# A change to a kernel

A Trainium2 kernel in raw Bass. Each change is traced through the code before it is run; then its result is given, and at the end why.

## The inputs

From the reference program:

~~~python
kernel_name = 'mk_conv_preact_d2_conv_nchw64_ce596e'
_drawn_inputs = setup_inputs
def setup_inputs(seed: int = 0):
    np.random.seed(seed)
    _w = jnp.asarray
    def _rec_inputs():
        import jax
        import jax.numpy as jnp
        _gk = jax.random.key(seed)
        x = 1.508e-05 + 1 * jax.random.normal(jax.random.fold_in(_gk, 1), (16, 64, 256, 256), jnp.float32)
        return x
    x = _rec_inputs()
    def _L0_conv_setup():
        import jax, jax.numpy as jnp
        import numpy as np
        from jax import lax
        EPS = 1e-08
        def _depthwise_sobel(x):
            c = x.shape[1]
            kx = jnp.array([[-1.0, 0.0, 1.0], [-2.0, 0.0, 2.0], [-1.0, 0.0, 1.0]], dtype=x.dtype)
            ky = jnp.array([[1.0, 2.0, 1.0], [0.0, 0.0, 0.0], [-1.0, -2.0, -1.0]], dtype=x.dtype)
            wx = jnp.tile(kx[None, None], (c, 1, 1, 1))
            wy = jnp.tile(ky[None, None], (c, 1, 1, 1))
            dn = lax.conv_dimension_numbers(x.shape, wx.shape, ('NCHW', 'OIHW', 'NCHW'))
            gx = lax.conv_general_dilated(x, wx, window_strides=(1, 1), padding='SAME', dimension_numbers=dn, feature_group_count=c)
            gy = lax.conv_general_dilated(x, wy, window_strides=(1, 1), padding='SAME', dimension_numbers=dn, feature_group_count=c)
            return jnp.sqrt(gx * gx + gy * gy + EPS)
        key = jax.random.key(seed)
        x = jax.random.normal(key, (16, 64, 256, 256), dtype=jnp.float32)
        return {'x': x}
    _L0_conv_all = _L0_conv_setup()
    _L0_conv_in = {k: v for k, v in _L0_conv_all.items() if k in ()}
    del _L0_conv_all
    def _L1_conv_setup():
        import jax, jax.numpy as jnp
        import numpy as np
        NC = 64
        B, H, W = (32, 128, 128)
        key = jax.random.key(seed)
        kx, = jax.random.split(key, 1)
        x = jax.random.normal(kx, (B, NC, H, W), dtype=jnp.float32)
        exp_param = jnp.eye(NC, dtype=jnp.float32)[:, :, None, None]
        bias = jnp.zeros((NC, 1, 1), dtype=jnp.float32)
        return {'x': x, 'exp_param': exp_param, 'bias': bias}
    _L1_conv_all = _L1_conv_setup()
    _L1_conv_in = {k: v for k, v in _L1_conv_all.items() if k in ('exp_param', 'bias', )}
    del _L1_conv_all
    return {
        "x": x,
        "L1_conv_exp_param": _L1_conv_in["exp_param"],
        "L1_conv_bias": _L1_conv_in["bias"],
    }
def setup_inputs(seed=0):
    import zlib
    import numpy as np
    out = dict(_drawn_inputs(seed))
    spreads = {'L1_conv_bias': (0.0, 0.419)}
    factors = {}
    for name, (base, spread) in spreads.items():
        noise = np.random.default_rng([zlib.crc32(name.encode()), seed]).standard_normal(out[name].shape)
        drawn = base * np.exp(spread * noise) if base else spread * noise
        out[name] = jnp.asarray(drawn.astype(out[name].dtype))
    for name, factor in factors.items():
        out[name] = (out[name] * factor).astype(out[name].dtype)
    return out
~~~

## The kernel

This version passes the check below.

~~~python
from contextlib import ExitStack
import concourse.bass as bass
from concourse import mybir
F32 = mybir.dt.float32
ALU = mybir.AluOpType
ACT = mybir.ActivationFunctionType
P = 128
ROWS = 4
BANK = 512
STAT = 6
GN_EPS = 1e-5
SOBEL_EPS = 1e-8
LOG_SHIFT = 0.1
def build(nc, x, exp_param, bias, eye, neg_eye, group_mean, out):
    IMAGES, C, H, W = x.shape
    HALF = H // 2
    N = ROWS * W
    CH = HALF // ROWS
    PAIRS = CH // 2
    GROUP = 4
    BN = N // BANK
    BROWS = BANK // W
    LATE = 12
    EARLY = CH - LATE
    BOXED = EARLY - 2
    LAG = LATE + 2
    SHARE = 192
    MINE = N - SHARE
    WARM_A, WARM_Y, WARM_B = 3, 6, 3
    assert 2 * C == P and HALF % (2 * ROWS) == 0 and BANK % W == 0 and EARLY % 4 == 0 and LATE % GROUP == 0
    x_dram = x.rearrange("b c (h r) w -> b h c (r w)", h=2)
    out_dram = out.rearrange("b c (h r) w -> b h c (r w)", h=2)
    with ExitStack() as ctx:
        def sb(name, shape):
            return ctx.enter_context(nc.sbuf_tensor(name, shape, F32))
        def ps(name):
            return [ctx.enter_context(nc.psum_tensor(f"{name}{u}", [P, N], F32)) for u in range(4)]
        def sem(name):
            return ctx.enter_context(nc.semaphore(name))
        image = sb("image", [P, (HALF + 2) * W])
        pair_sum = sb("pair_sum", [P, 2, ROWS, W + 2])
        box = sb("box", [P, 2 * ROWS, W + 1])
        work = [sb(f"work{i}", [P, N])[:] for i in range(2)]
        top_box = sb("top_box", [P, 1, W + 1])
        late = sb("late", [P, LATE * N])
        plus = sb("plus", [P, P])
        minus = sb("minus", [P, P])
        grp = sb("grp", [P, P])
        mix = sb("mix", [P, P])
        bias_sb = sb("bias_sb", [P, 1])
        eps_sobel = sb("eps_sobel", [P, 1])
        eps_gn = sb("eps_gn", [P, 1])
        shift = sb("shift", [P, 1])
        bn = sb("bn", [P, CH * BN * STAT])
        aggr = sb("aggr", [P, 2])
        gx = sb("gx", [P, 2])
        sx = sb("sx", [P, 4])
        y_sum = sb("y_sum", [P, CH])
        y_sq = sb("y_sq", [P, CH])
        ry = sb("ry", [P, 2])
        my = sb("my", [P, 2])
        gy = sb("gy", [P, 2])
        sy = sb("sy", [P, 5])
        log_var = sb("log_var", [P, 1])
        scale_y = sb("scale_y", [P, 1])
        psum = ps("psum")
        mix_psum = psum[2:]
        p_buf = logs = work
        top_pair = work[1][:, 0:W + 2].rearrange("p (r w) -> p r w", r=1)
        box_flat = box.rearrange("p r w -> p (r w)")
        pair_flat = pair_sum.rearrange("p u r w -> p u (r w)")
        exps = [pair_flat[:, u, 0:N] for u in range(2)]
        const_in = sem("const_in")
        const_set = sem("const_set")
        mix_zero = sem("mix_zero")
        halo_in = sem("halo_in")
        chunk_in = [sem("chunk_in0"), sem("chunk_in1")]
        late_loaded = sem("late_loaded")
        boxed_loaded = sem("boxed_loaded")
        boxed_in = sem("boxed_in")
        late_in = sem("late_in")
        chunk_out = [sem("chunk_out0"), sem("chunk_out1")]
        FIRST_IN = [(EARLY // GROUP + 1) // 2 * 32, EARLY // GROUP // 2 * 32]
        PAIR_IN = [EARLY // 4 * 32, (EARLY // 4 - 1) * 32]
        PAIR_OUT = CH // 4 * 32
        bn_done = sem("bn_done")
        x_stat = sem("x_stat")
        x_grouped = sem("x_grouped")
        padded = sem("padded")
        pairs_done = sem("pairs_done")
        top_done = sem("top_done")
        box_done = sem("box_done")
        carry_used = sem("carry_used")
        p_ready = sem("p_ready")
        q_ready = sem("q_ready")
        p_squared = sem("p_squared")
        q_squared = sem("q_squared")
        summed = sem("summed")
        pe_summed = sem("pe_summed")
        rooted = sem("rooted")
        y_ready = sem("y_ready")
        y_squared = sem("y_squared")
        y_stat = sem("y_stat")
        y_grouped = sem("y_grouped")
        y_scaled = sem("y_scaled")
        clamped = sem("clamped")
        logged = sem("logged")
        mixed = sem("mixed")
        exped = sem("exped")
        final = sem("final")
        dve_final = sem("dve_final")
        PADS = 5
        CONSTS = 7
        LATE_IN = LATE // 2 * 16
        LATE_LOADED = LATE // GROUP * 32
        X_STATS = 8
        Y_STATS = 7
        def rows(k, n=N, ahead=0):
            return image[:, bass.ds(k * N + (1 + ahead) * W, n)]
        def rows3(k, ahead=0):
            return rows(k, ahead=ahead).rearrange("p (r w) -> p r w", w=W)
        def first_loads():
            late = [(k, late_in, 8 * (k - EARLY)) for k in range(EARLY, CH, GROUP)]
            early = [(k, chunk_in[k // GROUP % 2], 32 * (k // GROUP // 2)) for k in range(0, EARLY, GROUP)]
            order = []
            while early or late:
                order.append(late.pop(0) if late and len(early) <= 2 * len(late) - 2 or not early else early.pop(0))
            return order
        block = ctx.enter_context(nc.Block())
        @block.sync
        def _(sp):
            def load(n, k, dst, count, signal):
                for h in range(2):
                    sp.dma_start(dst[h * C:(h + 1) * C, :],
                                 x_dram[bass.ds(n, 1), h, :, bass.ds(k * N, count * N)].rearrange("b c f -> (b c) f")
                                 ).then_inc(signal, 16)
            def place(k, count=1):
                return image[:, bass.ds(k * N + W, count * N)]
            def halos(n):
                sp.dma_start(image[C:P, 0:W],
                             x_dram[bass.ds(n, 1), 0, :, (HALF - 1) * W:HALF * W].rearrange("b c f -> (b c) f")
                             ).then_inc(halo_in, 16)
                sp.dma_start(image[0:C, (HALF + 1) * W:(HALF + 2) * W],
                             x_dram[bass.ds(n, 1), 1, :, 0:W].rearrange("b c f -> (b c) f")
                             ).then_inc(halo_in, 16)
            def store(n, pair, v):
                sp.wait_ge(final, n * CH + 2 * pair + 2)
                sp.wait_ge(dve_final, n * CH + 2 * pair + 2)
                for h in range(2):
                    sp.dma_start(out_dram[bass.ds(n, 1), h, :, bass.ds(pair * (2 * N), 2 * N)].rearrange("b c f -> (b c) f"),
                                 image[h * C:(h + 1) * C, bass.ds(pair * (2 * N) + W, 2 * N)]).then_inc(chunk_out[v], 16)
            def stored(n, quad, v):
                sp.wait_ge(chunk_out[v], n * PAIR_OUT + 32 * quad + 32)
            for k, signal, landed in first_loads():
                if landed > 0:
                    sp.wait_ge(signal, landed)
                load(0, k, place(k, GROUP), GROUP, signal)
            halos(0)
            for dst, src in ((plus[:], eye), (minus[:], neg_eye), (grp[:], group_mean)):
                sp.dma_start(dst, src).then_inc(const_in, 16)
            sp.wait_ge(mix_zero, 1)
            for h in range(2):
                sp.dma_start(mix[h * C:(h + 1) * C, h * C:(h + 1) * C],
                             exp_param.rearrange("i j a b -> i (j a b)")).then_inc(const_in, 16)
                sp.dma_start(bias_sb[h * C:(h + 1) * C, :],
                             bias.rearrange("c a b -> c (a b)")).then_inc(const_in, 16)
            with sp.Fori(0, IMAGES - 1) as n:
                sp.wait_ge(late_in, n * LATE_IN + LATE_IN)
                for g in range(LATE // GROUP):
                    load(n + 1, EARLY + g * GROUP, late[:, g * GROUP * N:(g + 1) * GROUP * N], GROUP, late_loaded)
                sp.wait_ge(pairs_done, n * CH + CH)
                halos(n + 1)
                sp.wait_ge(q_ready, n * CH + CH)
                sp.wait_ge(p_ready, n * CH + CH)
                load(n + 1, BOXED, box_flat[:, 0:2 * N], 2, boxed_loaded)
                store(n, 0, 0)
                store(n, 1, 1)
                def replace(pair, quad, v):
                    stored(n, quad, v)
                    sp.wait_ge(chunk_in[v], n * PAIR_IN[v] + (32 * quad + FIRST_IN[v]))
                    load(n + 1, 2 * pair, place(2 * pair, 2), 2, chunk_in[v])
                    store(n, pair + 2, v)
                with sp.Fori(0, EARLY // 4 - 1) as t:
                    for v in range(2):
                        replace(2 * t + v, t, v)
                replace(EARLY // 2 - 2, EARLY // 4 - 1, 0)
                stored(n, EARLY // 4 - 1, 1)
                sp.wait_ge(boxed_loaded, n * 32 + 32)
                sp.dma_start(place(BOXED, 2), box_flat[:, 0:2 * N]).then_inc(boxed_in, 16)
                store(n, EARLY // 2 + 1, 1)
                for pair in range(EARLY // 2, PAIRS):
                    stored(n, pair // 2, pair % 2)
                    sp.wait_ge(late_loaded, n * LATE_LOADED + LATE_LOADED)
                    sp.dma_start(place(2 * pair, 2), late[:, (2 * pair - EARLY) * N:(2 * pair - EARLY + 2) * N]
                                 ).then_inc(late_in, 16)
                    if pair + 2 < PAIRS:
                        store(n, pair + 2, pair % 2)
            last = IMAGES - 1
            with sp.Fori(0, PAIRS // 2) as t:
                for v in range(2):
                    store(last, 2 * t + v, v)
            for v in range(2):
                stored(last, CH // 4 - 1, v)
        @block.gpsimd
        def _(pool):
            nc.gpsimd.memset(mix[:], 0.0).then_inc(mix_zero, 1)
            for t, v in ((eps_sobel, SOBEL_EPS), (eps_gn, GN_EPS), (shift, LOG_SHIFT)):
                nc.gpsimd.memset(t[:], v).then_inc(const_set, 1)
            def pair_rows(n, k, u):
                if not (isinstance(k, int) and k < 2):
                    pool.wait_ge(box_done, n * CH + k - 1)
                nc.gpsimd.tensor_tensor(pair_sum[:, u, :, 1:W + 1], rows3(k), rows3(k, ahead=1),
                                        ALU.add).then_inc(pairs_done, 1)
            def finish(n, k, u):
                pool.wait_ge(exped, n * CH + k + 1)
                nc.gpsimd.tensor_tensor(rows(k, MINE), exps[u][:, 0:MINE], rows(k, MINE), ALU.add).then_inc(final, 1)
            def rest_of_pairs(n):
                with pool.Fori(0, EARLY // 2 - 2) as t:
                    for u in range(2):
                        pair_rows(n, 2 * t + 2 + u, u)
                pair_rows(n, EARLY - 2, 0)
                pool.wait_ge(late_in, n * LATE_IN + LATE_IN)
                pair_rows(n, EARLY - 1, 1)
                with pool.Fori(0, LATE // 2 - 1) as t:
                    for u in range(2):
                        pair_rows(n, 2 * t + EARLY + u, u)
                pair_rows(n, CH - 2, 0)
                pool.wait_ge(padded, n * PADS + PADS)
                pool.wait_ge(halo_in, n * 32 + 32)
                pair_rows(n, CH - 1, 1)
            pool.wait_ge(bn_done, CH)
            pair_rows(0, 0, 0)
            pair_rows(0, 1, 1)
            with pool.Fori(0, IMAGES - 1) as n:
                rest_of_pairs(n)
                with pool.Fori(0, PAIRS - 1) as t:
                    for u in range(2):
                        finish(n, 2 * t + u, u)
                pool.wait_ge(bn_done, n * CH + CH + LAG + 3)
                finish(n, CH - 2, 0)
                pool.wait_ge(final, n * CH + CH - 1)
                pool.wait_ge(dve_final, n * CH + CH - 1)
                pair_rows(n + 1, 0, 0)
                finish(n, CH - 1, 1)
                pool.wait_ge(final, n * CH + CH)
                pool.wait_ge(dve_final, n * CH + CH)
                pair_rows(n + 1, 1, 1)
            rest_of_pairs(IMAGES - 1)
            with pool.Fori(0, PAIRS) as t:
                for u in range(2):
                    finish(IMAGES - 1, 2 * t + u, u)
        @block.vector
        def _(dve):
            v = nc.vector
            def chunk_stats(k, tile, at):
                for b in range(BN):
                    i = v.bn_stats(bn[:, bass.ds(k * (BN * STAT) + b * STAT, STAT)], tile[:, bass.ds(at + b * BANK, BANK)])
                i.then_inc(bn_done, 1)
            def x_aggregate(n):
                s = n * X_STATS
                dve.wait_ge(bn_done, n * CH + CH)
                v.memset(sx[:, 2:3], 0.0)
                v.bn_aggr(aggr[:], bn[:]).then_inc(x_stat, 1)
                dve.wait_ge(x_stat, s + 1)
                v.scalar_tensor_tensor(out=aggr[:, 1:2], in0=aggr[:, 0:1], scalar=aggr[:, 0:1], in1=aggr[:, 1:2],
                                       op0=ALU.mult, op1=ALU.add).then_inc(x_stat, 1)
            def x_group(n):
                s = n * X_STATS
                dve.wait_ge(x_grouped, n + 1)
                v.tensor_copy(gx[:], psum[0][:, 0:2]).then_inc(x_stat, 1)
                dve.wait_ge(x_stat, s + 3)
                v.tensor_scalar(sx[:, 0:1], gx[:, 0:1], 2.0, None, ALU.mult).then_inc(x_stat, 1)
                v.tensor_scalar(sx[:, 1:2], gx[:, 0:1], bias_sb[:, 0:1], -1.0, ALU.add, ALU.mult)
                v.tensor_scalar(sx[:, 2:3], gx[:, 0:1], gx[:, 0:1], None, ALU.mult).then_inc(x_stat, 1)
                dve.wait_ge(x_stat, s + 5)
                v.tensor_tensor(sx[:, 2:3], gx[:, 1:2], sx[:, 2:3], ALU.subtract).then_inc(x_stat, 1)
                dve.wait_ge(x_stat, s + 6)
                v.tensor_scalar(sx[:, 3:4], sx[:, 2:3], GN_EPS, 0.5, ALU.add, ALU.mult).then_inc(x_stat, 1)
                dve.wait_ge(x_stat, s + 7)
                v.reciprocal(sx[:, 3:4], sx[:, 3:4]).then_inc(x_stat, 1)
            def top(n):
                dve.wait_ge(halo_in, n * 32 + 32)
                dve.wait_ge(padded, n * PADS + PADS - 1)
                v.tensor_tensor(top_pair[:, 0, 1:W + 1], image[:, 0:W], image[:, W:2 * W], ALU.add).then_inc(top_done, 1)
                dve.wait_ge(top_done, 2 * n + 1)
                v.tensor_tensor(top_box[:, 0], top_pair[:, 0, 0:W + 1], top_pair[:, 0, 1:W + 2],
                                ALU.add).then_inc(top_done, 1)
            def boxes(n, k, u):
                dve.wait_ge(pairs_done, n * CH + k + 1)
                if isinstance(k, int) and k == 1:
                    dve.wait_ge(padded, n * PADS + PADS)
                if not (isinstance(k, int) and k < 2):
                    dve.wait_ge(carry_used, n * CH + k)
                    dve.wait_ge(p_ready, n * CH + k)
                v.tensor_tensor(box[:, u * ROWS:(u + 1) * ROWS], pair_sum[:, u, :, 0:W + 1], pair_sum[:, u, :, 1:W + 2],
                                ALU.add).then_inc(box_done, 1)
            def p_difference(n, k, u):
                dve.wait_ge(box_done, n * CH + k + 1)
                if isinstance(k, int) and k == 0:
                    dve.wait_ge(top_done, 2 * n + 2)
                if not (isinstance(k, int) and k < 2):
                    dve.wait_ge(summed, n * CH + k - 1)
                    dve.wait_ge(pe_summed, n * CH + k - 1)
                dst = p_buf[u].rearrange("p (r w) -> p r w", w=W)
                if u == 0:
                    above = top_box if isinstance(k, int) and k == 0 else box[:, 2 * ROWS - 1:2 * ROWS]
                    v.tensor_tensor(dst[:, 0:1], above[:, :, 1:W + 1], box[:, 0:1, 0:W], ALU.subtract)
                    v.tensor_tensor(dst[:, 1:ROWS], box[:, 0:ROWS - 1, 1:W + 1], box[:, 1:ROWS, 0:W],
                                    ALU.subtract).then_inc(p_ready, 1)
                else:
                    v.tensor_tensor(dst, box[:, ROWS - 1:2 * ROWS - 1, 1:W + 1], box[:, ROWS:2 * ROWS, 0:W],
                                    ALU.subtract).then_inc(p_ready, 1)
            def add_squares(n, k, z):
                dve.wait_ge(q_squared, n * CH + k + 1)
                v.tensor_tensor(psum[z][:, 0:BANK], psum[z][:, 0:BANK], p_buf[z % 2][:, 0:BANK], ALU.add).then_inc(summed, 1)
            def add_root(n, k, z):
                dve.wait_ge(rooted, n * CH + k + 1)
                v.scalar_tensor_tensor(out=rows(k), in0=psum[z][:], scalar=bias_sb[:, 0:1], in1=rows(k), op0=ALU.add,
                                       op1=ALU.add, accum_out=y_sum[:, bass.ds(k, 1)]).then_inc(y_ready, 1)
            def phase_a(n):
                top(n)
                for k in range(4):
                    boxes(n, k, k % 2)
                    if k == 3:
                        add_root(n, 0, 0)
                    p_difference(n, k, k % 2)
                    if k > 0:
                        add_squares(n, k - 1, k - 1)
                with dve.Fori(0, CH // 4 - 1) as t:
                    for j in range(4):
                        k = 4 * t + 4 + j
                        boxes(n, k, j % 2)
                        add_root(n, k - 3, (j + 1) % 4)
                        p_difference(n, k, j % 2)
                        add_squares(n, k - 1, (j + 3) % 4)
                add_root(n, CH - 3, 1)
                add_squares(n, CH - 1, 3)
                add_root(n, CH - 2, 2)
                add_root(n, CH - 1, 3)
            def y_stats(n, between):
                s = n * Y_STATS
                dve.wait_ge(y_ready, n * CH + CH)
                v.reduce_sum(ry[:, 0:1], y_sum[:], mybir.AxisListType.X).then_inc(y_stat, 1)
                between(0)
                dve.wait_ge(y_squared, n * CH + CH)
                v.reduce_sum(ry[:, 1:2], y_sq[:], mybir.AxisListType.X).then_inc(y_stat, 1)
                dve.wait_ge(y_stat, s + 2)
                v.tensor_scalar(my[:, 0:1], ry[:, 0:1], 1.0 / (HALF * W), bias_sb[:, 0:1], ALU.mult, ALU.subtract)
                v.tensor_scalar(my[:, 1:2], ry[:, 1:2], 1.0 / (HALF * W), None, ALU.mult).then_inc(y_stat, 1)
                dve.wait_ge(y_grouped, n + 1)
                v.tensor_tensor(sy[:, 0:1], psum[0][:, 0:1], gx[:, 0:1], ALU.subtract).then_inc(y_stat, 1)
                v.tensor_copy(gy[:], psum[0][:, 0:2])
                v.tensor_scalar(sy[:, 4:5], psum[0][:, 0:1], bias_sb[:, 0:1], None, ALU.add).then_inc(y_stat, 1)
                dve.wait_ge(y_stat, s + 5)
                v.tensor_tensor(sy[:, 1:2], sy[:, 0:1], sy[:, 0:1], ALU.mult).then_inc(y_stat, 1)
                dve.wait_ge(y_stat, s + 6)
                v.tensor_tensor(sy[:, 2:3], gy[:, 1:2], sy[:, 1:2], ALU.subtract).then_inc(y_stat, 1)
            def clamp(n, k, u):
                if not (isinstance(k, int) and k < 2):
                    dve.wait_ge(mixed, n * CH + k - 1)
                v.tensor_scalar(logs[u], rows(k), sy[:, 4:5], sy[:, 4:5], ALU.max, ALU.subtract).then_inc(clamped, 1)
            def finish_share(n, k, u):
                dve.wait_ge(exped, n * CH + k + 1)
                v.tensor_tensor(rows(k, N)[:, MINE:N], exps[u][:, MINE:N], rows(k, N)[:, MINE:N], ALU.add).then_inc(dve_final, 1)
            def phase_b(n, more):
                def late_stats(j):
                    if more:
                        if j == 0:
                            dve.wait_ge(late_loaded, n * LATE_LOADED + LATE_LOADED)
                        if j == LATE:
                            dve.wait_ge(boxed_loaded, n * 32 + 32)
                        if j < LATE:
                            chunk_stats(EARLY + j, late, j * N)
                        else:
                            chunk_stats(BOXED + j - LATE, box_flat, (j - LATE) * N)
                y_stats(n, late_stats)
                clamp(n, 0, 0)
                clamp(n, 1, 1)
                late_stats(1)
                for k in range(2, LAG):
                    clamp(n, k, k % 2)
                    late_stats(k)
                    finish_share(n, k - 2, k % 2)
                def early_stats(k, quad, v, odd):
                    if more:
                        if not odd:
                            dve.wait_ge(chunk_in[v], n * PAIR_IN[v] + (32 * quad + FIRST_IN[v] + 32))
                        chunk_stats(k, image, k * N + W)
                with dve.Fori(0, (CH - LAG - 2) // 4) as t:
                    for j in range(4):
                        clamp(n, 4 * t + j + LAG, j % 2)
                        early_stats(4 * t + j, t, j // 2, j % 2)
                        finish_share(n, 4 * t + j + LAG - 2, j % 2)
                for k in range(CH - 2, CH):
                    clamp(n, k, k % 2)
                    finish_share(n, k - 2, k % 2)
                early_stats(CH - 2 - LAG, (CH - 2 - LAG) // 4, (CH - 2 - LAG) // 2 % 2, 0)
                finish_share(n, CH - 2, 0)
                early_stats(CH - 1 - LAG, (CH - 1 - LAG) // 4, (CH - 1 - LAG) // 2 % 2, 1)
                if more:
                    x_aggregate(n + 1)
                finish_share(n, CH - 1, 1)
                if more:
                    x_group(n + 1)
                    dve.wait_ge(boxed_in, n * 16 + 16)
            for first, signal, landed in first_loads():
                dve.wait_ge(signal, landed + 32)
                for k in range(first, first + GROUP):
                    chunk_stats(k, image, k * N + W)
            dve.wait_ge(const_in, 16 * CONSTS)
            x_aggregate(0)
            x_group(0)
            with dve.Fori(0, IMAGES - 1) as n:
                phase_a(n)
                phase_b(n, True)
            phase_a(IMAGES - 1)
            phase_b(IMAGES - 1, False)
        @block.scalar
        def _(act):
            a = nc.scalar
            def pad(n, first):
                act.wait_ge(x_stat, n * X_STATS + 4)
                a.copy(image[0:C, 0:W], gx[0:C, 0:1].broadcast_to([C, W])).then_inc(padded, 1)
                a.copy(image[C:P, (HALF + 1) * W:(HALF + 2) * W], gx[C:P, 0:1].broadcast_to([C, W])).then_inc(padded, 1)
                a.copy(top_pair[:, 0, 0:W + 2:W + 1], sx[:, 0:1].broadcast_to([P, 2])).then_inc(padded, 1)
                for u in range(2):
                    if not first:
                        act.wait_ge(final, n * CH - 1 + u)
                        act.wait_ge(dve_final, n * CH - 1 + u)
                    a.copy(pair_flat[:, u, 0:ROWS * (W + 2)].rearrange("p (r w) -> p r w", w=W + 2)[:, :, 0:W + 2:W + 1],
                           sx[:, 0:1].broadcast_to([P, 2 * ROWS]).rearrange("p (r c) -> p r c", c=2)).then_inc(padded, 1)
                    if u == 0:
                        a.preload_act_table_set("sqrt_and_others")
            def square_p(n, k, u):
                act.wait_ge(p_ready, n * CH + k + 1)
                a.activation(p_buf[u], p_buf[u], ACT.Square).then_inc(p_squared, 1)
            def square_q(n, k, z):
                act.wait_ge(q_ready, n * CH + k + 1)
                a.activation(psum[z][:], psum[z][:], ACT.Square).then_inc(q_squared, 1)
            def root(n, k, z):
                act.wait_ge(summed, n * CH + k + 1)
                act.wait_ge(pe_summed, n * CH + k + 1)
                a.activation(psum[z][:], psum[z][:], ACT.Sqrt, bias=eps_sobel[:, 0:1], scale=sx[:, 3:4]).then_inc(rooted, 1)
            def square_y(n, k, z):
                act.wait_ge(y_ready, n * CH + k + 1)
                a.activation(psum[z][:], rows(k), ACT.Square, bias=sx[:, 1:2],
                             accum_out=y_sq[:, bass.ds(k, 1)]).then_inc(y_squared, 1)
            def phase_a(n, first=False):
                pad(n, first)
                for k in range(4):
                    square_p(n, k, k % 2)
                    square_q(n, k, k)
                    if k == 1:
                        act.wait_ge(x_stat, n * X_STATS + X_STATS)
                    if k > 0:
                        root(n, k - 1, k - 1)
                square_y(n, 0, 0)
                with act.Fori(0, CH // 4 - 1) as t:
                    for j in range(4):
                        k = 4 * t + 4 + j
                        square_p(n, k, j % 2)
                        square_y(n, k - 3, (j + 1) % 4)
                        square_q(n, k, j)
                        root(n, k - 1, (j + 3) % 4)
                root(n, CH - 1, 3)
                for k in range(CH - 3, CH):
                    square_y(n, k, k % 4)
            def log(n, k, u):
                act.wait_ge(clamped, n * CH + k + 1)
                a.activation(logs[u], logs[u], ACT.Ln, bias=shift[:, 0:1], scale=scale_y[:, 0:1]).then_inc(logged, 1)
            def exp(n, k, u):
                act.wait_ge(mixed, n * CH + k + 1)
                if not (isinstance(k, int) and k < 2):
                    act.wait_ge(final, n * CH + k - 1)
                    act.wait_ge(dve_final, n * CH + k - 1)
                a.activation(exps[u], mix_psum[u][:], ACT.Exp).then_inc(exped, 1)
            def phase_b(n):
                a.preload_act_table_set("natural_log_exp_and_others")
                act.wait_ge(y_stat, n * Y_STATS + Y_STATS)
                a.activation(log_var[:], sy[:, 2:3], ACT.Ln, bias=eps_gn[:, 0:1]).then_inc(y_scaled, 1)
                act.wait_ge(y_scaled, 2 * n + 1)
                a.activation(scale_y[:], log_var[:], ACT.Exp, scale=-0.5).then_inc(y_scaled, 1)
                act.wait_ge(y_scaled, 2 * n + 2)
                log(n, 0, 0)
                log(n, 1, 1)
                exp(n, 0, 0)
                log(n, 2, 0)
                exp(n, 1, 1)
                log(n, 3, 1)
                exp(n, 2, 0)
                with act.Fori(0, PAIRS - 2) as t:
                    for u in range(2):
                        k = 2 * t + 4 + u
                        log(n, k, u)
                        exp(n, k - 1, 1 - u)
                exp(n, CH - 1, 1)
            act.wait_ge(const_set, 3)
            phase_a(0, True)
            phase_b(0)
            with act.Fori(1, IMAGES) as n:
                phase_a(n)
                phase_b(n)
        @block.tensor
        def _(pe):
            def q_difference(n, k, z):
                pe.wait_ge(box_done, n * CH + k + 1)
                if isinstance(k, int) and k == 0:
                    pe.wait_ge(top_done, 2 * n + 2)
                if not (isinstance(k, int) and k < 4):
                    pe.wait_ge(y_squared, n * CH + k - 3)
                for bank in range(BN):
                    dst = psum[z][:, bank * BANK:(bank + 1) * BANK]
                    r = z % 2 * ROWS + bank * BROWS
                    nc.tensor.matmul(dst, plus[:], box[:, r:r + BROWS, 1:W + 1], start=True, stop=False)
                    if r == 0:
                        above = top_box[:, 0] if isinstance(k, int) and k == 0 else box[:, 2 * ROWS - 1]
                        nc.tensor.matmul(dst[:, 0:W], minus[:], above[:, 0:W], start=False, stop=False)
                        i = nc.tensor.matmul(dst[:, W:BANK], minus[:], box[:, 0:BROWS - 1, 0:W], start=False, stop=True)
                    else:
                        i = nc.tensor.matmul(dst, minus[:], box[:, r - 1:r - 1 + BROWS, 0:W], start=False, stop=True)
                    if bank == 0:
                        i.then_inc(carry_used, 1)
                i.then_inc(q_ready, 1)
            def sum_squares(n, k, z):
                pe.wait_ge(q_squared, n * CH + k + 1)
                for bank in range(1, BN):
                    columns = slice(bank * BANK, (bank + 1) * BANK)
                    i = nc.tensor.matmul(psum[z][:, columns], plus[:], p_buf[z % 2][:, columns], start=False, stop=True,
                                         skip_group_check=True)
                i.then_inc(pe_summed, 1)
            def warm(count, z):
                for _ in range(count):
                    nc.tensor.matmul(psum[z][:, 0:BANK], plus[:], image[:, W:W + BANK], start=True, stop=True)
            def group(src, signal):
                nc.tensor.matmul(psum[0][:, 0:2], grp[:], src[:], start=True, stop=True).then_inc(signal, 1)
            def mix_channels(n, k, u):
                pe.wait_ge(logged, n * CH + k + 1)
                if not (isinstance(k, int) and k < 2):
                    pe.wait_ge(exped, n * CH + k - 1)
                for b in range(BN):
                    i = nc.tensor.matmul(mix_psum[u][:, b * BANK:(b + 1) * BANK], mix[:], logs[u][:, b * BANK:(b + 1) * BANK],
                                         start=True, stop=True)
                i.then_inc(mixed, 1)
            pe.wait_ge(const_in, 16 * CONSTS)
            with pe.Fori(0, IMAGES) as n:
                pe.wait_ge(x_stat, n * X_STATS + 2)
                group(aggr, x_grouped)
                warm(WARM_A, 1)
                q_difference(n, 0, 0)
                for k in range(1, 4):
                    q_difference(n, k, k)
                    sum_squares(n, k - 1, k - 1)
                with pe.Fori(0, CH // 4 - 1) as t:
                    for j in range(4):
                        k = 4 * t + 4 + j
                        q_difference(n, k, j)
                        sum_squares(n, k - 1, (j + 3) % 4)
                sum_squares(n, CH - 1, 3)
                pe.wait_ge(y_squared, n * CH + CH - 3)
                warm(WARM_Y, 0)
                pe.wait_ge(y_stat, n * Y_STATS + 3)
                group(my, y_grouped)
                warm(WARM_B, 1)
                mix_channels(n, 0, 0)
                mix_channels(n, 1, 1)
                with pe.Fori(0, PAIRS - 1) as t:
                    for u in range(2):
                        mix_channels(n, 2 * t + 2 + u, u)
def kernel(x, L1_conv_exp_param, L1_conv_bias):
    import numpy as np
    import concourse.bacc as bacc
    from concourse.bass_utils import run_bass_kernel_spmd
    nc = bacc.Bacc("TRN2", target_bir_lowering=False, num_devices=1)
    part = np.arange(P)
    channel = part % (P // 2)
    eye = np.eye(P, dtype=np.float32)
    same_group = (channel[:, None] // 2 == channel[None, :] // 2).astype(np.float32) / 4
    arrays = {
        "x": np.ascontiguousarray(x),
        "exp_param": np.ascontiguousarray(L1_conv_exp_param),
        "bias": np.ascontiguousarray(L1_conv_bias),
        "eye": eye,
        "neg_eye": -eye,
        "group_mean": same_group,
    }
    aps = [nc.dram_tensor(k, a.shape, mybir.dt.from_np(a.dtype), kind="ExternalInput").ap() for k, a in arrays.items()]
    out = nc.dram_tensor("out", x.shape, F32, kind="ExternalOutput").ap()
    build(nc, *aps, out)
    r = run_bass_kernel_spmd(nc, [arrays], core_ids=[0])
    return r.results[0]["out"]
~~~

## The check

Each version is built for the chip and then run in the instruction-level simulator with its race detector on. The run must end, and the outputs must be finite and agree with the reference within bounds. A version can fail by a data race, a semaphore race, a deadlock, NaN or inf, wrong values, a read of memory that it has not written, or a refusal by the build. The simulator fills memory that was never written with NaN and refuses most reads of bytes that still belong to an earlier tile.

## Change 1, to the kernel above

~~~diff
--- before.py
+++ after.py
@@ -113,6 +113,7 @@
         CONSTS = 7
         LATE_IN = LATE // 2 * 16
         LATE_LOADED = LATE // GROUP * 32
+        PE_SUMS = CH - 1
         X_STATS = 8
         Y_STATS = 7
         def rows(k, n=N, ahead=0):
@@ -287,8 +288,8 @@
                                 ALU.add).then_inc(top_done, 1)
             def boxes(n, k, u):
                 dve.wait_ge(pairs_done, n * CH + k + 1)
-                if isinstance(k, int) and k == 1:
-                    dve.wait_ge(padded, n * PADS + PADS)
+                if isinstance(k, int) and k < 2:
+                    dve.wait_ge(padded, n * PADS + PADS - 1 + k)
                 if not (isinstance(k, int) and k < 2):
                     dve.wait_ge(carry_used, n * CH + k)
                     dve.wait_ge(p_ready, n * CH + k)
@@ -300,7 +301,7 @@
                     dve.wait_ge(top_done, 2 * n + 2)
                 if not (isinstance(k, int) and k < 2):
                     dve.wait_ge(summed, n * CH + k - 1)
-                    dve.wait_ge(pe_summed, n * CH + k - 1)
+                    dve.wait_ge(pe_summed, n * PE_SUMS + k - 1)
                 dst = p_buf[u].rearrange("p (r w) -> p r w", w=W)
                 if u == 0:
                     above = top_box if isinstance(k, int) and k == 0 else box[:, 2 * ROWS - 1:2 * ROWS]
@@ -310,29 +311,34 @@
                 else:
                     v.tensor_tensor(dst, box[:, ROWS - 1:2 * ROWS - 1, 1:W + 1], box[:, ROWS:2 * ROWS, 0:W],
                                     ALU.subtract).then_inc(p_ready, 1)
-            def add_squares(n, k, z):
+            def add_squares(n, k, z, columns=BANK):
                 dve.wait_ge(q_squared, n * CH + k + 1)
-                v.tensor_tensor(psum[z][:, 0:BANK], psum[z][:, 0:BANK], p_buf[z % 2][:, 0:BANK], ALU.add).then_inc(summed, 1)
+                v.tensor_tensor(psum[z][:, 0:columns], psum[z][:, 0:columns], p_buf[z % 2][:, 0:columns],
+                                ALU.add).then_inc(summed, 1)
             def add_root(n, k, z):
                 dve.wait_ge(rooted, n * CH + k + 1)
                 v.scalar_tensor_tensor(out=rows(k), in0=psum[z][:], scalar=bias_sb[:, 0:1], in1=rows(k), op0=ALU.add,
                                        op1=ALU.add, accum_out=y_sum[:, bass.ds(k, 1)]).then_inc(y_ready, 1)
             def phase_a(n):
-                top(n)
                 for k in range(4):
                     boxes(n, k, k % 2)
+                    if k == 0:
+                        top(n)
                     if k == 3:
                         add_root(n, 0, 0)
                     p_difference(n, k, k % 2)
                     if k > 0:
                         add_squares(n, k - 1, k - 1)
-                with dve.Fori(0, CH // 4 - 1) as t:
+                def step(k, j, columns=BANK):
+                    boxes(n, k, j % 2)
+                    add_root(n, k - 3, (j + 1) % 4)
+                    p_difference(n, k, j % 2)
+                    add_squares(n, k - 1, (j + 3) % 4, columns)
+                with dve.Fori(0, CH // 4 - 2) as t:
                     for j in range(4):
-                        k = 4 * t + 4 + j
-                        boxes(n, k, j % 2)
-                        add_root(n, k - 3, (j + 1) % 4)
-                        p_difference(n, k, j % 2)
-                        add_squares(n, k - 1, (j + 3) % 4)
+                        step(4 * t + 4 + j, j)
+                for j in range(4):
+                    step(CH - 4 + j, j, N if j == 3 else BANK)
                 add_root(n, CH - 3, 1)
                 add_squares(n, CH - 1, 3)
                 add_root(n, CH - 2, 2)
@@ -439,7 +445,8 @@
                 a.activation(psum[z][:], psum[z][:], ACT.Square).then_inc(q_squared, 1)
             def root(n, k, z):
                 act.wait_ge(summed, n * CH + k + 1)
-                act.wait_ge(pe_summed, n * CH + k + 1)
+                if not (isinstance(k, int) and k == CH - 2):
+                    act.wait_ge(pe_summed, n * PE_SUMS + (PE_SUMS if isinstance(k, int) and k == CH - 1 else k + 1))
                 a.activation(psum[z][:], psum[z][:], ACT.Sqrt, bias=eps_sobel[:, 0:1], scale=sx[:, 3:4]).then_inc(rooted, 1)
             def square_y(n, k, z):
                 act.wait_ge(y_ready, n * CH + k + 1)
@@ -455,16 +462,24 @@
                     if k > 0:
                         root(n, k - 1, k - 1)
                 square_y(n, 0, 0)
-                with act.Fori(0, CH // 4 - 1) as t:
-                    for j in range(4):
-                        k = 4 * t + 4 + j
-                        square_p(n, k, j % 2)
-                        square_y(n, k - 3, (j + 1) % 4)
+                def step(k, j):
+                    square_p(n, k, j % 2)
+                    square_y(n, k - 3, (j + 1) % 4)
+                    if isinstance(k, int) and k == CH - 1:
+                        root(n, k - 1, (j + 3) % 4)
+                        square_q(n, k, j)
+                    else:
                         square_q(n, k, j)
                         root(n, k - 1, (j + 3) % 4)
+                with act.Fori(0, CH // 4 - 2) as t:
+                    for j in range(4):
+                        step(4 * t + 4 + j, j)
+                for j in range(4):
+                    step(CH - 4 + j, j)
+                square_y(n, CH - 3, 1)
                 root(n, CH - 1, 3)
-                for k in range(CH - 3, CH):
-                    square_y(n, k, k % 4)
+                square_y(n, CH - 2, 2)
+                square_y(n, CH - 1, 3)
             def log(n, k, u):
                 act.wait_ge(clamped, n * CH + k + 1)
                 a.activation(logs[u], logs[u], ACT.Ln, bias=shift[:, 0:1], scale=scale_y[:, 0:1]).then_inc(logged, 1)
@@ -504,8 +519,6 @@
         def _(pe):
             def q_difference(n, k, z):
                 pe.wait_ge(box_done, n * CH + k + 1)
-                if isinstance(k, int) and k == 0:
-                    pe.wait_ge(top_done, 2 * n + 2)
                 if not (isinstance(k, int) and k < 4):
                     pe.wait_ge(y_squared, n * CH + k - 3)
                 for bank in range(BN):
@@ -513,9 +526,12 @@
                     r = z % 2 * ROWS + bank * BROWS
                     nc.tensor.matmul(dst, plus[:], box[:, r:r + BROWS, 1:W + 1], start=True, stop=False)
                     if r == 0:
-                        above = top_box[:, 0] if isinstance(k, int) and k == 0 else box[:, 2 * ROWS - 1]
-                        nc.tensor.matmul(dst[:, 0:W], minus[:], above[:, 0:W], start=False, stop=False)
-                        i = nc.tensor.matmul(dst[:, W:BANK], minus[:], box[:, 0:BROWS - 1, 0:W], start=False, stop=True)
+                        nc.tensor.matmul(dst[:, W:BANK], minus[:], box[:, 0:BROWS - 1, 0:W], start=False, stop=False)
+                        above = box[:, 2 * ROWS - 1]
+                        if isinstance(k, int) and k == 0:
+                            pe.wait_ge(top_done, 2 * n + 2)
+                            above = top_box[:, 0]
+                        i = nc.tensor.matmul(dst[:, 0:W], minus[:], above[:, 0:W], start=False, stop=True)
                     else:
                         i = nc.tensor.matmul(dst, minus[:], box[:, r - 1:r - 1 + BROWS, 0:W], start=False, stop=True)
                     if bank == 0:
@@ -550,11 +566,15 @@
                 for k in range(1, 4):
                     q_difference(n, k, k)
                     sum_squares(n, k - 1, k - 1)
-                with pe.Fori(0, CH // 4 - 1) as t:
+                with pe.Fori(0, CH // 4 - 2) as t:
                     for j in range(4):
                         k = 4 * t + 4 + j
                         q_difference(n, k, j)
                         sum_squares(n, k - 1, (j + 3) % 4)
+                for k in range(CH - 4, CH):
+                    q_difference(n, k, k % 4)
+                    if k < CH - 1:
+                        sum_squares(n, k - 1, (k - 1) % 4)
                 sum_squares(n, CH - 1, 3)
                 pe.wait_ge(y_squared, n * CH + CH - 3)
                 warm(WARM_Y, 0)
~~~

### Trace

1. The hunks, in order.
 - New constant `PE_SUMS = CH - 1` = 31.
 - `boxes`: waits `padded` for k = 0 and k = 1.
 - `p_difference`: its `pe_summed` wait is rescaled to 31 per image.
 - `add_squares`: gains `columns`. DVE `phase_a` puts `top` after `boxes(0)`, shortens the loop to CH//4-2 trips, and unrolls k = 28..31; k = 31 uses N columns for chunk 30.
 - ACT `root`: no `pe_summed` wait at k = 30, PE_SUMS at k = 31. ACT `phase_a`: tail unrolled, `root(30)` before `square_q(31)`, `square_y(29)` before `root(31)`.
 - PE `q_difference`: the `top_done` wait moves inside, and the two `minus` matmuls swap. PE loop: tail unrolled, no `sum_squares(30)`.
 - Sizes: HALF = 128, W = 256, N = 1024, CH = 32, BN = 2, BROWS = 2.

2. Does the `pe_summed` count match 31? PE issues sums 0..2 in the prologue, then t = 0..5 gives k = 4..27 and sums 3..26. The tail k = 28, 29, 30 gives sums 27, 28, 29; k = 31 skips; then sum 31. That is 3 + 24 + 3 + 1 = 31, so the base for image n is n*31.

3. Are the rescaled waits high enough? `p_difference(k)` overwrites the p_buf of k-2 and waits for n*31 + k-1. At k = 2 this is 1 (sum 0 done); at k = 16 it is 15 (sum 14); at k = 31 it is 30, which is sums 0..29, and chunk 29 is the last user of p_buf[1]. `root(k)` up to 29 waits for k+1, which is sum k. `root(31)` waits for n*31 + 31, which is sum 31. All match.

4. Chunk 30 without the PE sum: who adds bank 1 of psum[2]? `step(CH - 4 + j, j, N if j == 3 else BANK)` calls `add_squares(n, 30, 2, 1024)`. It reads psum[2] columns 0..1023 and p_buf[0], and writes psum[2]. One operand is in PSUM and one in SBUF, so the VectorE limit of one PSUM tensor input holds, as the Trainium skill's PSUM page states. Two banks in one VectorE access already occur in `add_root`, which reads `psum[z][:]`. The wait is `q_squared` n*32 + 31, `square_q(30)`. ACT issues `square_p(30)` ahead of that, and ScalarE is strict FIFO by the skill's TensorE page, so p_buf[0] is squared over all columns. `root(30)` waits for `summed` n*32 + 31, which is this add. Bank 1 is therefore added exactly once and ordered.

5. Do p_buf[0] and psum[2] have a later conflicting writer? The next writer of work[0] is `clamp(n, 0, 0)`, on DVE itself and after `y_ready` has reached n*32 + 32, which follows `root(30)`. psum[2] is next written by PE in `mix_channels(n, 0, 0)`, after `logged` and the y statistics. While DVE works on psum[2], PE uses psum[3] in `q_difference(31)` or psum[1] in `sum_squares(29)`, and ACT uses psum[0] in `square_y(28)`. The banks are distinct.

6. Does the new ACT order make a cycle? ACT at k = 31: `square_p(31)` needs p_ready 32; `square_y(28)` needs y_ready 29; `root(30)` needs summed 31; then `square_q(31)`.
 - DVE at k = 31: `boxes(31)` needs carry_used 31 and p_ready 31. `add_root(28)` needs rooted 29, from ACT step 29. `p_difference(31)` needs summed 30 and pe_summed 30. `add_squares(30)` needs q_squared 31, from ACT step 30. None needs `square_q(31)`.
 - PE `q_difference(31)` needs y_squared 28, which `square_y(27)` gives in ACT step 30, and sum 29 needs q_squared 30.
 There is no cycle here.

7. The end of the phase. DVE: `add_root(29)` (rooted 30, `root(29)` in ACT step 30), `add_squares(31)` (q_squared 32), `add_root(30)` (rooted 31), `add_root(31)` (rooted 32). ACT after `square_q(31)`: `square_y(29)` needs y_ready 30, given by the first of these. `root(31)` needs summed 32 and PE sum 31, both fed by q_squared 32, already issued. `square_y(30)` and `(31)` follow. The increments of `rooted` and `y_squared` stay in chunk order, so each value still names its chunk. PE's `y_squared` wait of 29 before `warm(WARM_Y, 0)` still means `square_y(28)` has left psum[0].

8. `boxes(0)` before `top`: does it read unpadded columns? Per image `padded` counts two image rows, top_pair, pair u = 0, pair u = 1. `PADS - 1 + k` is 4 for k = 0 and 5 for k = 1, so each pair buffer's edge columns are written before its box. The interior needs pairs_done n*32 + 1, which is present. `pair_rows(0)` reads image rows 1..5 only, so no halo is needed by this op. `top` keeps its own `halo_in` and `padded` waits.

9. Does `boxes(0)` overwrite live box bytes? For n ≥ 1 the box held staged chunks 18 and 19; the copy out is closed by `dve.wait_ge(boxed_in, n * 16 + 16)` at the end of `phase_b`. Pool's `pair_rows(2)` may start earlier now, at box_done n*32 + 1, but it writes pair_sum half 0, already consumed. Image row 1, read by `top`, is rewritten only by `add_root(0)`, later on DVE and behind `p_difference(0)`, which waits for top_done 2n + 2.

10. PE enters `q_difference(0)` before `top` finishes. psum[0] was last read by the gx copy. box_done n*32 + 1 comes from `boxes(0)`, behind padded 5n + 4, which stands behind ACT's x_stat 8n + 4 wait; the copy is x_stat 3. So the read is over before the matmul writes. The first two matmuls read box rows 0..1 only. `above = top_box[:, 0]` is read after the inner `top_done` wait.

11. The swapped matmuls. The `plus` matmul with start=True sets the bits of all 512 columns. `minus` then accumulates on columns 256..511 and next on 0..255; both add under the skill's has_written rule. For r = 0 the `i` that raises `carry_used` and closes the group is now the matmul reading box row 7, the carry itself. PE matmuls complete in order, so the count covers every earlier read. `boxes(k+1)` overwriting row 7 is therefore held back.

12. Tail names and types: `step` closes over n; k = 28..31 are ints, and the int tests only pick k < 2, k < 4, k == 0, 30 or 31. `root(27)` waits for n*31 + 28, which is sum 27. Buffer parity 28%4 = 0 agrees with j. Loop trips 6*4 + 4 + 4 = 32 chunks on each engine.

13. Weighing: no fault was found. The riskiest new access is the N-wide DVE add over psum[2] in place of the PE sum, closed by `dve.wait_ge(q_squared, n * CH + k + 1)` before it and `act.wait_ge(summed, n * CH + k + 1)` after it. The 31-per-image count agrees with all its waits. The forecast is that this version passes.

Verdict before the run: it passes the check (chance of passing: 92 in 100).

### Result

The version passed the check.

## Why change 1 passed

A near version failed with a data race:

~~~text
RaceCondition: Single-core race (core 0)
READ(pair_sum) without proper synchronization with prior op WRITE(pair_sum) which is Activation instruction #4, but this READ is only synchronized with Activation instructions through #0.
Prior Instruction I-2185 : ACT TensorCopy out=[dt.float32@pair_sum_set:[[2064, 128], [258, 4], [257, 2]]] in=[dt.float32@sx_set:[[4, 128], [0, 4], [0, 2]]]  update:S[padded]++1
Current Instruction I-996 : DVE TensorTensor wait:S[pairs_done]>=R[DVE_tmp_993] out=[dt.float32@box_set:[[2056, 128], [1, 1028]]] in=[dt.float32@pair_sum_set:[[2064, 128], [258, 4], [1, 257]], dt.float32@pair_sum_set+1:[[2064, 128], [258, 4], [1, 257]]] op=AluOpType.add  update:S[box_done]++1
~~~

From that version to this one:

~~~diff
--- before.py
+++ after.py
@@ -289,6 +289,6 @@
             def boxes(n, k, u):
                 dve.wait_ge(pairs_done, n * CH + k + 1)
-                if isinstance(k, int) and k == 1:
-                    dve.wait_ge(padded, n * PADS + PADS)
+                if isinstance(k, int) and k < 2:
+                    dve.wait_ge(padded, n * PADS + PADS - 1 + k)
                 if not (isinstance(k, int) and k < 2):
                     dve.wait_ge(carry_used, n * CH + k)
~~~

The likeliest place to break was `boxes(n, 0, 0)`, moved ahead of `top(n)`. In the kernel before the change `top` came first, and its `dve.wait_ge(padded, n * PADS + PADS - 1)` also covered the box op behind it on the same queue. That wait now comes after the read.

`dve.wait_ge(padded, n * PADS + PADS - 1 + k)` replaces it. ACT raises `padded` in order: two image rows, `top_pair`, `pair_sum` half 0, half 1. So 5n + 4 covers half 0's edge columns for k = 0, and 5n + 5 covers half 1's for k = 1.

The near version kept the wait for `k == 1` only. Its message shows the result: I-2185, the ACT copy with strides `[258, 4], [257, 2]`, writes half 0's edges, and DVE I-996 reads that half with only a `pairs_done` wait. The message gives no k, but the read must be `boxes(n, 0, 0)`: every later box op of an image stands behind a `padded` wait on the DVE queue. `pairs_done` counts Pool's writes of the interior columns, and at the count for k = 0 it orders nothing after that image's ACT copy.

The deciding rule, from the code and the message: where no drain or barrier stands between, each engine that writes part of the read bytes must be ordered before the read, by a wait for it or through a chain of waits; a wait for one writer that had not itself waited for the other does not cover the other. For the other edits, 31 `pe_summed` increments per image match every wait, and chunk 30's bank 1 is added once, by DVE.

The trace in hindsight. The forecast was right. Step 8 decided it: it counts the five `padded` increments and pairs 4 with k = 0 and 5 with k = 1; the first is the very wait whose absence failed in the near version. Steps 2 to 4 close the other main risk; the recount 3 + 24 + 3 + 1 = 31 holds.

Step 9 has one false phrase: image row 1 is "rewritten only by `add_root(0)`". `finish` and SP's load for the next image also write that row, both later in the image, so its conclusion stands. Step 5 is false where it says that psum[2] is next written by `mix_channels(n, 0, 0)`: on ACT, `root(30)` and `square_y(30)` write it first, behind their `summed` and `y_ready` waits. Its `sum_squares(29)` has also finished before the add, because `p_difference(31)` waits for pe_summed n*31 + 30, so the step's conclusion stands too.

The pass settles, for the simulator, the tail's new ACT order (steps 6 and 7) and the swapped `minus` matmuls (step 11). A chip run: not run.

To carry over. When an operation is moved ahead of another on the same queue, list the waits it inherited from the one it passed. Check that every engine writing part of its input, padding columns included, is still waited for.
